# A change to a kernel

A Trainium2 kernel in raw Bass. Each change is traced through the code before it is run; then its result is given, and at the end why.

## The inputs

From the reference program:

~~~python
kernel_name = 'mk_seq_postln_d2_jaxref_r8_b3adc5'
~~~

The reference program's inputs, by name, type and shape:

~~~text
L0_attn_x: float32 [4, 1024, 128]
L0_attn_W_in: float32 [512, 128]
L0_attn_conv_w: float32 [256, 1, 4]
L0_attn_conv_b: float32 [256]
L0_attn_W_x: float32 [33, 256]
L0_attn_W_dt: float32 [256, 1]
L0_attn_b_dt: float32 [256]
L0_attn_A_log: float32 [256, 16]
L0_attn_D_param: float32 [256]
L0_attn_W_out: float32 [128, 256]
L0_ffn_gate_w: float32 [16, 128]
L0_ffn_w_gate_up: float32 [16, 128, 128]
L0_ffn_w_down: float32 [16, 64, 128]
L0_ffn_shared_w_gate: float32 [352, 128]
L0_ffn_shared_w_up: float32 [352, 128]
L0_ffn_shared_w_down: float32 [128, 352]
L0_ffn_shared_gate_w: float32 [1, 128]
L1_attn_W_ih: float32 [80, 128]
L1_attn_W_hh: float32 [80, 20]
L1_attn_b_ih: float32 [80]
L1_attn_b_hh: float32 [80]
L1_attn_W_mu: float32 [3, 20]
L1_attn_b_mu: float32 [3]
L1_attn_W_sig: float32 [1, 20]
L1_attn_b_sig: float32 [1]
L1_ffn_router_w: float32 [4, 128, 4]
L1_ffn_router_b: float32 [4, 4]
L1_ffn_ln_g: float32 [4, 4, 128]
L1_ffn_ln_b: float32 [4, 4, 128]
L1_ffn_w1: float32 [4, 4, 128, 512]
L1_ffn_b1: float32 [4, 4, 512]
L1_ffn_w2: float32 [4, 4, 512, 128]
L1_ffn_b2: float32 [4, 4, 128]
~~~

## The kernel

This version passes the check below. Parts that the changes do not touch are left out, as marked.

~~~python
from contextlib import ExitStack
import concourse.bass as bass
from concourse import mybir
F32 = mybir.dt.float32
BF16 = mybir.dt.bfloat16
ALU = mybir.AluOpType
ACT = mybir.ActivationFunctionType
P = 128
B, T, D = 4, 1024, 128
TAPS = 4
DI, S = 256, 16
NB = DI // P
HALF = 512
NH = T // HALF
CH = 128
NCH = T // CH
CT = B * CH
E0, F0, SH = 16, 64, 352
SB = -(-SH // P)
U0 = E0 * F0 // P + SB
PE_ = 20
L, E1, F1 = 4, 4, 512
FB = F1 // P
EPS = 1e-5
NEVER = -3.0e38
def program(nc, A, out):
    dram = lambda n: A[n]
    with ExitStack() as top:
        def sbuf(name, shape, dt=F32, ctx=top):
            return ctx.enter_context(nc.sbuf_tensor(name, shape, dt))
        def psum(name, shape, dt=F32, ctx=top):
            return ctx.enter_context(nc.psum_tensor(name, shape, dt))
        def sem(name):
            return top.enter_context(nc.semaphore(name))
        X = sbuf("X", [P, B, TAPS - 1 + T])
# ... lines 36 to 40 left out
def mamba(nc, A, ctx, X, ident, sem):
    def sbuf(name, shape, dt=F32):
        return ctx.enter_context(nc.sbuf_tensor(name, shape, dt))
    PAD = TAPS - 1
# ... lines 45 to 79 left out
    acc_y = ctx.enter_context(nc.psum_tensor("acc_y", [P, NB, NH, HALF], F32))
    acc_b = ctx.enter_context(nc.psum_tensor("acc_b", [P, NH, HALF], F32))
    acc_c = ctx.enter_context(nc.psum_tensor("acc_c", [P, NH, HALF], F32))
# ... lines 83 to 115 left out
    NS = NB * S
    with nc.Block() as block:
# ... lines 118 to 158 left out
            def conv(b):
                for h in range(NH):
                    mm = nc.tensor.matmul(acc_c[:, h, :], w_in[:, P:2 * P],
                                          X[:, bass.ds(b, 1), PAD + h * HALF:PAD + (h + 1) * HALF],
                                          start=True, stop=True)
                mm.then_inc(in_done, 1)
                for h in range(NH):
                    for k in range(TAPS):
                        mm = nc.tensor.matmul(acc_b[:, h, :], w_tap[:, k, :],
                                              X[:, bass.ds(b, 1), k + h * HALF:k + (h + 1) * HALF],
                                              start=(k == 0), stop=(k == TAPS - 1))
                mm.then_inc(conv_done, 1)
            def project(b):
                def z(j, acc):
                    for h in range(NH):
                        mm = nc.tensor.matmul(acc[:, h, :], w_in[:, DI + j * P:DI + (j + 1) * P],
                                              X[:, bass.ds(b, 1), PAD + h * HALF:PAD + (h + 1) * HALF],
                                              start=True, stop=True)
                    mm.then_inc(z_done, 1)
# ... lines 178 to 195 left out
                def b_rows(s_, first):
                    if not first:
                        pe.wait_ge(b_copied, b * (S + 2) + s_ + 1)
                    for h in range(NH):
                        mm = nc.tensor.matmul(acc_b[:, h, :], pick[:, bass.ds(s_, 1), :],
                                              parts[:, h * HALF:(h + 1) * HALF], start=True, stop=True)
                    mm.then_inc(b_done, 1)
                def c_rows(s_):
                    pe.wait_ge(weighed_done, b * NS + s_ * 2 + 2)
                    for h in range(NH):
                        mm = nc.tensor.matmul(acc_c[:, h, :], pick[:, bass.ds(s_ + S, 1), :],
                                              parts[:, h * HALF:(h + 1) * HALF], start=True, stop=True)
                    mm.then_inc(c_done, 1)
# ... lines 209 to 232 left out
            def leave(b):
                for h in range(NH):
                    for j in range(NB):
                        mm = nc.tensor.matmul(acc_y[:, 0, h, :], w_out[:, j, :], du[:, j, h * HALF:(h + 1) * HALF],
                                              start=(j == 0), stop=(j == NB - 1))
                    mm.then_inc(out_done, 1)
# ... lines 239 to 252 left out
        def _(act):
            act.wait_ge(loaded, 13 * 16)
            nc.scalar.activation(a_exp[:, :, :], a_log[:, :, :], ACT.Exp).then_inc(a_exp_done, 1)
            with act.Fori(0, B) as b:
# ... lines 257 to 275 left out
                def b_copy(s_, slot, first):
                    act.wait_ge(b_done, b * (S + 2) + s_ + 1)
                    if not first:
                        act.wait_ge(drive_done, b * NS + s_ * 2 + 1)
                    nc.scalar.copy(b_row[:, slot, :], acc_b[:, :, :].rearrange("p h t -> p (h t)")).then_inc(b_copied, 1)
                b_copy(0, 0, True)
                act.preload_act_table(ACT.Exp)
# ... lines 283 to 294 left out
        def _(dve):
# ... lines 296 to 301 left out
            for j in range(NB):
                nc.vector.tensor_scalar(d_diag[:, j, :], ident[:, :], d_par[:, j:j + 1], None, ALU.mult).then_inc(prep, 1)
            dve.sem_inc(scan_done, 2 * NB)
            dve.sem_inc(drive_done, 3)
            dve.sem_inc(b_copied, 1)
            dve.sem_inc(weighed_done, 2)
            dve.sem_inc(summed, 2)
            dve.sem_inc(x_added, 1)
            def conv(b):
                v = acc_c[:, :, :].rearrange("p h t -> p (h t)")
                dve.wait_ge(in_done, b + 1)
                nc.vector.tensor_scalar(conv1[:, :], v, conv_w1[:, TAPS - 1:TAPS], None, ALU.mult).then_inc(taps_done, 1)
                for lag in range(1, TAPS):
                    dve.wait_ge(taps_done, b * TAPS + lag)
                    nc.vector.scalar_tensor_tensor(out=conv1[:, lag:], in0=v[:, 0:T - lag],
                                                   scalar=conv_w1[:, TAPS - 1 - lag:TAPS - lag], in1=conv1[:, lag:],
                                                   op0=ALU.mult, op1=ALU.add).then_inc(taps_done, 1)
            def project(b):
                dve.wait_ge(ssm_done, b + 1)
# ... lines 321 to 330 left out
                for j, acc in ((0, acc_y[:, 1, :, :]), (1, acc_b[:, :, :])):
                    dve.wait_ge(soft_abs, b * NB + (j + 1))
                    nc.vector.tensor_scalar(delta[:, j, :], acc.rearrange("p h t -> p (h t)"), b_dt[:, j:j + 1], 0.0,
                                            ALU.add, ALU.max).then_inc(dt_taken, 1)
                    dve.wait_ge(soft_exp, b * NB + (j + 1))
                    nc.vector.tensor_scalar(t_abs[:, j, :], t_exp[:, j, :], 1.0, None, ALU.add).then_inc(soft_inc, 1)
                    dve.wait_ge(soft_inc, b * NB + (j + 1))
                    nc.vector.scalar_tensor_tensor(out=t_abs[:, j, :], in0=t_abs[:, j, :], scalar=-1.0, in1=t_exp[:, j, :],
                                                   op0=ALU.add, op1=ALU.subtract).then_inc(soft_step, 1)
            def scan(b):
                for j in range(NB):
                    dve.wait_ge(soft_fixed, b * NB + (j + 1))
                    dve.wait_ge(soft_ln, b * NB + (j + 1))
                    nc.vector.tensor_tensor(delta[:, j, :], delta[:, j, :], t_ln[:, j, :], ALU.add).then_inc(delta_done, 1)
                    dve.wait_ge(delta_done, b * NB + (j + 1))
                    nc.vector.tensor_tensor(du[:, j, :], delta[:, j, :], xd[:, j, :], ALU.mult).then_inc(du_done, 1)
                with dve.Fori(0, S // 2) as sp_:
                    for k in range(2):
                        for j in range(NB):
# ... lines 350 to 353 left out
                            nc.vector.tensor_tensor_scan(state[:, j, :], decay[:, NB * k + j, :], drive[:, NB * k + j, :], 0.0,
                                                         ALU.mult, ALU.add).then_inc(scan_done, 1)
                        for j in range(NB):
                            n = b * NS + sp_ * 4 + (2 * k + j)
# ... lines 358 to 368 left out
            def leave(b):
                for h in range(NH):
                    x_h = X[:, bass.ds(b, 1), PAD + h * HALF:PAD + (h + 1) * HALF].rearrange("p o t -> p (o t)")
                    dve.wait_ge(out_done, b * NH + (h + 1))
                    nc.vector.tensor_tensor(x_h, x_h, acc_y[:, 0, h, :], ALU.add).then_inc(x_added, 1)
            conv(0)
            project(0)
# ... lines 376 to 382 left out
def after_mamba(nc, A, ctx, X, ident, sem, out):
    def sbuf(name, shape, dt=F32):
        return ctx.enter_context(nc.sbuf_tensor(name, shape, dt))
    def psum(name, shape, dt=F32):
        return ctx.enter_context(nc.psum_tensor(name, shape, dt))
    ones = sbuf("ones", [P, P])
    scratch = sbuf("scratch", [P, 1])
    mean_w = sbuf("mean_w", [P, P])
    minus_half = sbuf("minus_half", [P, B])
    w_router0 = sbuf("w_router0", [P, E0])
# ... lines 393 to 408 left out
    crest0 = sbuf("crest0", [P, B, E0])
    combT0 = sbuf("combT0", [96, CT], BF16)
    share = sbuf("share", [P, CT])
    res0 = sbuf("res0", [P, CT])
    mid_x = sbuf("mid_x", [P, CT])
    x2 = sbuf("x2", [P, CT])
    xtok = sbuf("xtok", [P, NCH, B, D])
    silu = sbuf("silu", [P, CT])
    hid0 = sbuf("hid0", [P, CT])
    hid0w = sbuf("hid0w", [P, 2, CT])
    w_ih = sbuf("w_ih", [P, P])
    w_hh = sbuf("w_hh", [PE_ + 2, P])
    hist = sbuf("hist", [PE_ + 2, B, CH + 1])
    hprev = sbuf("hprev", [PE_ + 2, B, CH])
    gate_t = sbuf("gate_t", [P, B])
    cand = sbuf("cand", [32, B])
    keep = sbuf("keep", [64, B])
    add_c = sbuf("add_c", [64, B])
    cell = sbuf("cell", [64, B])
    cell_t = sbuf("cell_t", [96, B])
    w_mu = sbuf("w_mu", [PE_ + 2, 4])
    w_mub = sbuf("w_mub", [PE_ + 2, 4, P])
    steps = sbuf("steps", [P, 2, T])
    icol = sbuf("icol", [P, NCH])
    causal = sbuf("causal", [P, (2 * NCH - 1) * CH], BF16)
    mw = sbuf("mw", [P, 2, CT])
    mdrive = sbuf("mdrive", [P, CT])
    mu = sbuf("mu", [P, B, CH + 1])
    esig = sbuf("esig", [P, CT])
    at_a = sbuf("at_a", [P, CT])
    at_b = sbuf("at_b", [P, CT])
    xl = sbuf("xl", [P, 2, CT])
    xhat = sbuf("xhat", [P, CT])
    comb_b = sbuf("comb_b", [P, E1, CT])
    hid1 = sbuf("hid1", [P, 2, CT])
    weighted = sbuf("weighted", [P, 2, CT])
    at_z, at_q, at_w, at_m, at_s = weighted, xhat, hid1, comb_b, xl
    ss = sbuf("ss", [P, B])
    rnorm = sbuf("rnorm", [P, B])
    rtok = sbuf("rtok", [P, B, D])
    stats = sbuf("stats", [P, B, 6])
    mv = sbuf("mv", [P, B, 2])
    vtok = sbuf("vtok", [P, B])
    rstd_t = sbuf("rstd_t", [P, B])
    ntok = sbuf("ntok", [P, B, D])
    w1 = sbuf("w1", [P, L * E1, F1])
    w2 = sbuf("w2", [P, L * E1 * FB, D])
    w_router1 = sbuf("w_router1", [P, L * E1])
    b_router1 = sbuf("b_router1", [P, L, B, E1])
    ln_g = sbuf("ln_g", [P, L * E1])
    ln_b = sbuf("ln_b", [P, L * E1])
    b1 = sbuf("b1", [P, L * E1 * FB])
    b1f = sbuf("b1f", [P, L * E1 * FB])
    b2 = sbuf("b2", [P, L * E1])
    pick1 = sbuf("pick1", [96, E1, P], BF16)
    logit1 = sbuf("logit1", [P, B, 16])
    left1 = sbuf("left1", [P, B, 16])
    top1 = sbuf("top1", [P, B, 8])
    mid1 = sbuf("mid1", [P, B, 1])
    arg1 = sbuf("arg1", [P, B, E1])
    tanh1 = sbuf("tanh1", [P, B, E1])
    half1 = sbuf("half1", [P, B, E1])
    mask1 = sbuf("mask1", [P, B, E1])
    comb1 = sbuf("comb1", [P, B, E1])
    comb3_1 = sbuf("comb3_1", [P, B, 96], BF16)
    crest1 = sbuf("crest1", [P, B, E1])
    combT1 = sbuf("combT1", [96, CT], BF16)
    x3 = sbuf("x3", [P, CT])
    result = sbuf("result", [P, CT])
    p_gates = psum("p_gates", [P, B, CH])
    p_hid = psum("p_hid", [P, 2, CT])
    p_acc1 = psum("p_acc1", [P, CT])
    p_misc1 = psum("p_misc1", [P, CT])
    p_gate = psum("p_gate", [P, CT])
    p_up = psum("p_up", [P, CT])
    p_acc0 = psum("p_acc0", [P, CT])
    class Norm:
        def __init__(self, name, misc, small, centred, square):
            self.misc, self.small = misc, small
            self.centred, self.square = centred, square
            self.var = sbuf(name + "_var", [P, B])
            self.rstd = sbuf(name + "_rstd", [P, B])
            self.src_ready = sem(name + "_src_ready")
            self.mean_done = sem(name + "_mean_done")
            self.centred_done = sem(name + "_centred_done")
            self.square_done = sem(name + "_square_done")
# ... lines 495 to 499 left out
    n0 = Norm("n0", p_gate, p_up, hid0, silu)
    n1 = Norm("n1", p_misc1, p_acc1, mdrive, esig)
    loaded = sem("r_loaded")
    loaded_w = sem("r_loaded_w")
# ... lines 504 to 549 left out
    sq_done = sem("a_sq_done")
    ss_summed = sem("a_ss_summed")
    ss_done = sem("a_ss_done")
    rn_done = sem("a_rn_done")
    rt_done = sem("a_rt_done")
    st_done = sem("a_st_done")
    mv_done = sem("a_mv_done")
    vt_done = sem("a_vt_done")
    rs_done = sem("a_rs_done")
    nt_done = sem("a_nt_done")
    x3t_done = sem("a_x3t_done")
    g_logit = sem("f1_logit")
    g_arg = sem("f1_arg")
    g_tanh = sem("f1_tanh")
    g_step = sem("f1_step")
    g_comb = sem("f1_comb")
    g_combT = sem("f1_combT")
    g_combT_taken = sem("f1_combT_taken")
    g_rows = sem("f1_rows")
    g_rows_taken = sem("f1_rows_taken")
    g_h = sem("f1_h")
    g_gelu = sem("f1_gelu")
    g_weighted = sem("f1_weighted")
    g_summed = sem("f1_summed")
    g_y = sem("f1_y")
    g_x = sem("f1_x")
    NL = L + 1
    UN = E1 * FB
    tile = lambda t, j: t[:, j * P:(j + 1) * P]
    flat = lambda t: t.rearrange("p b t -> p (b t)")
    def norm_pe(nm, n, src, extra=None):
        pe = nc.tensor
        pe.wait_ge(nm.src_ready, n + 1)
        nc.tensor.matmul(nm.misc[:, :], mean_w[:, :], src, start=True, stop=True).then_inc(nm.mean_done, 1)
        if extra is not None:
            extra()
        yield
        yield
        pe.wait_ge(nm.square_done, n + 1)
        for j in range(B):
            mm = nc.tensor.matmul(nm.small[:, 448 + j:449 + j], tile(nm.square, j), mean_w[:, 0:1],
                                  start=True, stop=True)
        mm.then_inc(nm.var_done, 1)
        yield
        yield
        pe.wait_ge(nm.rstd_done, n + 1)
        for j in range(B):
            mm = nc.tensor.matmul(tile(nm.misc, j), nm.rstd[:, j:j + 1].to_broadcast([P, P]), ident[:, :],
                                  start=True, stop=True)
        mm.then_inc(nm.rstd_rows, 1)
        yield
    def norm_act(nm, n):
        yield
        nc.scalar.wait_ge(nm.centred_done, n + 1)
        nc.scalar.activation(nm.square[:, :], nm.centred[:, :], ACT.Square).then_inc(nm.square_done, 1)
        yield
        yield
        yield
        yield
    def norm_dve(nm, n, src, dst):
        dve = nc.vector
        dve.wait_ge(nm.mean_done, n + 1)
        nc.vector.tensor_tensor(nm.centred[:, :], src, nm.misc[:, :], ALU.subtract).then_inc(nm.centred_done, 1)
        yield
        yield
        dve.wait_ge(nm.var_done, n + 1)
        nc.vector.tensor_scalar(nm.var[:, :], nm.small[:, 448:448 + B], EPS, None, ALU.add).then_inc(nm.var_taken, 1)
        yield
        yield
        dve.wait_ge(nm.rstd_rows, n + 1)
        dve.wait_ge(nm.centred_done, n + 1)
        nc.vector.tensor_tensor(dst, nm.centred[:, :], nm.misc[:, :], ALU.mult).then_inc(nm.out_done, 1)
        yield
    def norm_pool(nm, n):
        yield
        yield
        nc.gpsimd.wait_ge(nm.var_taken, n + 1)
        nc.gpsimd.tensor_tensor(nm.rstd[:, :], nm.var[:, :], minus_half[:, :], ALU.pow).then_inc(nm.rstd_done, 1)
        yield
        yield
        yield
    def choose_dve(n, E, W, bank, bias, logit, left, top, mid, arg, half, mask, comb, tanh_, comb3, crest, s_logit, s_step, s_arg, s_tanh, s_comb):
        dve = nc.vector
        dve.wait_ge(s_logit, n + 1)
        found = bank[:, 0:B * E].rearrange("p (b e) -> p b e", b=B)
        if bias is None:
            nc.vector.tensor_copy(logit[:, :, 0:E], found).then_inc(s_step, 1)
        else:
            nc.vector.tensor_tensor(logit[:, :, 0:E], found, bias, ALU.add).then_inc(s_step, 1)
        dve.wait_ge(s_step, n * 9 + 1)
        nc.vector.memset(scratch[:, :], 0.0)
        for j in range(B):
# ... lines 642 to 644 left out
        dve.wait_ge(s_step, n * 9 + 2)
        nc.vector.tensor_tensor(mid[:, :, :], top[:, :, 0:1], top[:, :, 1:2], ALU.add).then_inc(s_step, 1)
        dve.wait_ge(s_step, n * 9 + 3)
        nc.vector.scalar_tensor_tensor(out=arg[:, :, :], in0=mid[:, :, :].to_broadcast([P, B, E]), scalar=-0.5,
                                       in1=logit[:, :, 0:E], op0=ALU.mult, op1=ALU.add).then_inc(s_arg, 1)
        nc.vector.memset(top[:, :, 2:8], -NEVER).then_inc(s_step, 1)
        dve.wait_ge(s_step, n * 9 + 4)
# ... lines 652 to 657 left out
        dve.wait_ge(s_tanh, n + 1)
        nc.vector.tensor_scalar(half[:, :, :], tanh_[:, :, :], 0.5, 0.5, ALU.mult, ALU.add)
        dve.wait_ge(s_step, n * 9 + 5)
        nc.vector.tensor_tensor(mask[:, :, :], left[:, :, 0:E], logit[:, :, 0:E], ALU.not_equal).then_inc(s_step, 1)
# ... lines 662 to 671 left out
    def choose_act(n, arg, tanh_, s_arg, s_tanh):
        nc.scalar.wait_ge(s_arg, n + 1)
        nc.scalar.activation(tanh_[:, :, :], arg[:, :, :], ACT.Tanh).then_inc(s_tanh, 1)
    def layer0_pe(q):
# ... lines 676 to 679 left out
        yield
        yield from norm_pe(n0, 2 * q, res0[:, :])
        if isinstance(q, int) and q == 0:
            pe.wait_ge(loaded, 15 * 16)
        pe.wait_ge(n0.out_done, 2 * q + 1)
        for j in range(B):
            mm = nc.tensor.matmul(p_up[:, j * E0:(j + 1) * E0], tile(mid_x, j), w_router0[:, :], start=True, stop=True)
        mm.then_inc(logit_done, 1)
        yield
        nc.tensor.matmul(p_gate[:, :], w_share[:, :].to_broadcast([P, P]), mid_x[:, :], start=True, stop=True)\
            .then_inc(share_done, 1)
        for _ in range(3):
# ... lines 692 to 699 left out
        for u in range(U0):
            n = q * U0 + u
            if u:
                pe.wait_ge(hidw_done, n)
            nc.tensor.matmul(p_gate[:, :], w_gate[:, u, :], mid_x[:, :], start=True, stop=True).then_inc(gate_done, 1)
            yield
            nc.tensor.matmul(p_up[:, :], w_up[:, u, :], mid_x[:, :], start=True, stop=True).then_inc(up_done, 1)
            yield
            if u < E0 // 2:
                pe.wait_ge(act0_done, n + 1)
                nc.tensor.matmul(p_gate[:, :], pair[:, u, :], combT0[:, :], start=True, stop=True)\
                    .then_inc(rows_done, 1)
            if u:
                nc.tensor.matmul(p_acc0[:, :], w_down[:, u - 1, :], hid0w[:, (u - 1) % 2, :],
                                 start=(u == 1), stop=False).then_inc(down_done, 1)
            yield
        pe.wait_ge(hidw_done, (q + 1) * U0)
        nc.tensor.matmul(p_acc0[:, :], w_down[:, U0 - 1, :], hid0w[:, (U0 - 1) % 2, :],
                         start=False, stop=True).then_inc(down_done, 1)
        yield
        yield from norm_pe(n0, 2 * q + 1, res0[:, :])
        pe.wait_ge(n0.out_done, 2 * q + 2)
        for j in range(B):
            mm = nc.tensor.transpose(p_up[:, j * P:(j + 1) * P], tile(x2, j), ident[:, :])
        mm.then_inc(xt_done, 1)
    def layer0_act(q):
        act = nc.scalar
        yield
        yield from norm_act(n0, 2 * q)
        yield
        act.wait_ge(share_done, q + 1)
# ... lines 731 to 735 left out
        act.wait_ge(combT_done, q + 1)
        nc.scalar.copy(combT0[:, :], p_up[0:96, :].bitcast(BF16)[:, 0:CT]).then_inc(combT_taken, 1)
        yield
        for u in range(U0):
# ... lines 740 to 744 left out
        yield
        yield from norm_act(n0, 2 * q + 1)
        act.wait_ge(xt_done, q + 1)
        if not isinstance(q, int) or q > 1:
            act.wait_ge(ss_done, q - 1)
        nc.scalar.copy(xtok[:, bass.ds(q, 1), :, :].rearrange("p o b d -> p (o b d)"), p_up[:, :]).then_inc(xt_ready, 1)
    def layer0_dve(q):
        dve = nc.vector
        nc.vector.tensor_copy(res0[:, :].rearrange("p (b t) -> p b t", b=B), X[:, :, bass.ds(q * CH + (TAPS - 1), CH)])\
            .then_inc(n0.src_ready, 1)
        yield
        yield from norm_dve(n0, 2 * q, res0[:, :], mid_x[:, :])
        yield from choose_dve(q, E0, E0, p_up, None, logit0, left0, top0, mid0, arg0, half0, mask0, comb0, tanh0, comb3_0, crest0,
                              logit_done, r_step, arg_done, tanh_done, comb_done)
        yield
        dve.wait_ge(share_tanh, q + 1)
        nc.vector.tensor_scalar(share[:, :], share[:, :], 0.25, 0.25, ALU.mult, ALU.add).then_inc(share_ready, 1)
        yield
        for u in range(U0):
# ... lines 764 to 768 left out
            nc.vector.scalar_tensor_tensor(out=hid0[:, :], in0=silu[:, :], scalar=1.0, in1=p_gate[:, :],
                                           op0=ALU.add, op1=ALU.mult).then_inc(act0_done, 1)
            dve.wait_ge(act0_done, n + 1)
            dve.wait_ge(up_done, n + 1)
# ... lines 773 to 777 left out
            if u < E0 // 2:
                dve.wait_ge(rows_done, q * (E0 // 2) + u + 1)
                weight = p_gate[:, :]
            else:
                dve.wait_ge(share_ready, q + 1)
                weight = share[:, :]
# ... lines 784 to 786 left out
        if not isinstance(q, int) or q:
            dve.wait_ge(in_gates, q)
        nc.vector.tensor_tensor(res0[:, :], mid_x[:, :], p_acc0[:, :], ALU.add).then_inc(n0.src_ready, 1)
        yield
        yield from norm_dve(n0, 2 * q + 1, res0[:, :], x2[:, :])
    ATT, LAYER = 25, UN + 7
    FOLD = 19 + 3 * U0
    def layer1_pe(q):
        pe = nc.tensor
        pe.wait_ge(h_saved, q + 1)
        if not isinstance(q, int) or q:
            pe.wait_ge(n1.out_done, q * NL)
        for g in range(4):
            if g >= 2:
                pe.wait_ge(mup_taken, q * 4 + (g - 1))
            nc.tensor.matmul(p_hid[:, g % 2, :], w_mub[:, g, :], hprev[:, :, :], start=True, stop=True).then_inc(mup_done, 1)
            yield
        for _ in range(6):
            yield
        pe.wait_ge(xt_ready, q + 1)
        pe.wait_ge(esig_done, q + 1)
        for i in range(NCH):
            pe.wait_ge(wm_done, q * NCH + i + 1)
            for j in range(B):
                mm = nc.tensor.matmul(tile(p_acc1, j), tile(at_m[:, i % 2, :], j), xtok[:, i, j, :],
                                 start=(i == 0 and j == 0), stop=False, skip_group_check=True)
            mm.then_inc(ctx_part, 1)
            yield
        pe.wait_ge(ws_done, (q + 1) * NCH)
        for j in range(B):
            mm = nc.tensor.matmul(p_misc1[:, j:j + 1], tile(at_s[:, 1, :], j), ones[:, 0:1], start=True, stop=True)
        mm.then_inc(ss_summed, 1)
        for _ in range(6):
            yield
        pe.wait_ge(nt_done, q + 1)
        for j in range(B):
            mm = nc.tensor.transpose(tile(p_misc1, j), ntok[:, j, :], ident[:, :])
        mm.then_inc(x3t_done, 1)
        yield
        for l in range(L):
            n = q * L + l
            src = x3[:, :] if l == 0 else xl[:, l % 2, :]
            def logits():
                for j in range(B):
                    mm = nc.tensor.matmul(p_hid[:, 0, j * E1:(j + 1) * E1], tile(src, j),
                                          w_router1[:, l * E1:(l + 1) * E1], start=True, stop=True)
                mm.then_inc(g_logit, 1)
            ln = norm_pe(n1, q * NL + l, src, logits)
            for s_ in range(5):
                next(ln)
                if s_ == 4:
                    pe.wait_ge(g_comb, 2 * n + 2)
                    for j in range(B):
                        mm = nc.tensor.transpose(p_hid[0:96, 1, :].bitcast(BF16)[:, j * P:(j + 1) * P],
                                                 comb3_1[:, j, :], ident_b[:, :])
                    mm.then_inc(g_combT, 1)
                yield
            pe.wait_ge(n1.out_done, q * NL + l + 1)
            for v in range(UN + 2):
                if v < E1:
                    if v == 0:
                        pe.wait_ge(g_combT_taken, n + 1)
                    else:
                        pe.wait_ge(g_rows_taken, n * E1 + v)
                    nc.tensor.matmul(p_misc1[:, :], pick1[:, v, :], combT1[:, :], start=True, stop=True)\
                        .then_inc(g_rows, 1)
                if v < UN:
                    if v >= 2:
                        pe.wait_ge(g_gelu, n * UN + v - 1)
                    nc.tensor.matmul(p_hid[:, v % 2, :], w1[:, l * E1 + v // FB, (v % FB) * P:(v % FB + 1) * P], xhat[:, :],
                                     start=True, stop=True).then_inc(g_h, 1)
                if v >= 2:
                    w = v - 2
                    e, f = w // FB, w % FB
                    pe.wait_ge(g_gelu, n * UN + w + 1)
                    if f == 0 and e == 1:
                        pe.wait_ge(g_rows_taken, (n + 1) * E1)
                    if f == 0 and e >= 2:
                        pe.wait_ge(g_weighted, n * E1 + e - 1)
                    nc.tensor.matmul((p_acc1, p_misc1)[e % 2][:, :], w2[:, (l * E1) * FB + w, :], hid1[:, w % 2, :],
                                     start=(f == 0), stop=(f == FB - 1)).then_inc(g_y, 1)
                yield
        yield from norm_pe(n1, q * NL + L, xl[:, L % 2, :])
    def layer1_act(q):
        act = nc.scalar
        for _ in range(3):
            yield
        act.wait_ge(mup_done, q * 4 + 4)
        nc.scalar.activation(esig[:, :], p_hid[:, 1, :], ACT.Exp, scale=-1.0).then_inc(esig_done, 1)
        for _ in range(4):
            yield
        for i in range(NCH):
            act.wait_ge(z_done, q * NCH + i + 1)
            if i:
                act.wait_ge(w_done, q * NCH + i)
            nc.scalar.activation(at_q[:, :], at_z[:, i % 2, :], ACT.Square).then_inc(q_done, 1)
            if i >= 2:
                act.wait_ge(wm_done, q * NCH + i - 1)
            act.wait_ge(q_done, q * NCH + i + 1)
            nc.scalar.activation(at_w[:, i % 2, :], at_q[:, :], ACT.Exp, scale=-1.0).then_inc(w_done, 1)
            yield
        for _ in range(9):
            yield
        act.wait_ge(x3t_done, q + 1)
        nc.scalar.copy(x3[:, :], p_misc1[:, :]).then_inc(n1.src_ready, 1)
        yield
        for l in range(L):
            n = q * L + l
            ln = norm_act(n1, q * NL + l)
            for s_ in range(5):
                next(ln)
                if s_ == 2:
                    choose_act(n, arg1, tanh1, g_arg, g_tanh)
                if s_ == 4:
                    act.wait_ge(g_combT, n + 1)
                    nc.scalar.copy(combT1[:, :], p_hid[0:96, 1, :].bitcast(BF16)[:, 0:CT]).then_inc(g_combT_taken, 1)
                yield
            for v in range(UN + 2):
                if v < E1:
                    act.wait_ge(g_rows, n * E1 + v + 1)
                    nc.scalar.copy(comb_b[:, v, :], p_misc1[:, :]).then_inc(g_rows_taken, 1)
                if v < UN:
                    act.wait_ge(g_h, n * UN + v + 1)
                    if v >= 2:
                        act.wait_ge(g_y, n * UN + v - 1)
                    nc.scalar.activation(hid1[:, v % 2, :], p_hid[:, v % 2, :], ACT.Gelu,
                                         bias=b1f[:, l * UN + v:l * UN + v + 1]).then_inc(g_gelu, 1)
                yield
        yield from norm_act(n1, q * NL + L)
    def layer1_dve(q):
        dve = nc.vector
        dve.wait_ge(mup_done, q * 4 + 1)
        nc.vector.tensor_scalar(mw[:, 0, :], p_hid[:, 0, :], 0.0, None, ALU.max).then_inc(mup_taken, 1)
        yield
        dve.wait_ge(mup_done, q * 4 + 2)
        nc.vector.tensor_scalar(mw[:, 1, :], p_hid[:, 1, :], 0.0, 1.0 / T, ALU.max, ALU.mult).then_inc(mup_taken, 1)
        yield
        dve.wait_ge(mup_done, q * 4 + 3)
        nc.vector.scalar_tensor_tensor(out=mdrive[:, :].rearrange("p (b t) -> p b t", b=B),
                                       in0=p_hid[:, 0, :].rearrange("p (b t) -> p b t", b=B), scalar=0.0,
                                       in1=steps[:, 0:1, bass.ds(q * CH, CH)].to_broadcast([P, B, CH]),
                                       op0=ALU.max, op1=ALU.mult).then_inc(mup_taken, 1)
        nc.vector.tensor_copy(mu[:, :, 0:1], mu[:, :, CH:CH + 1]).then_inc(mup_taken, 1)
        yield
        dve.wait_ge(mup_taken, q * 4 + 4)
        nc.vector.tensor_tensor(mdrive[:, :], mdrive[:, :], mw[:, 1, :], ALU.add).then_inc(m_step, 1)
        yield
        dve.wait_ge(m_step, q * 3 + 1)
        for j in range(B):
            mm = nc.vector.tensor_tensor_scan(mu[:, j, 1:CH + 1], tile(mw[:, 0, :], j), tile(mdrive, j), mu[:, j, 0:1],
                                              ALU.mult, ALU.add)
        mm.then_inc(mu_done, 1)
        dve.wait_ge(esig_done, q + 1)
        nc.vector.tensor_scalar(mw[:, 1, :], esig[:, :], 1.0, 0.5 ** 0.5, ALU.add, ALU.mult).then_inc(m_step, 1)
        yield
        dve.wait_ge(m_step, q * 3 + 2)
# ... lines 943 to 970 left out
        dve.wait_ge(ss_summed, q + 1)
        nc.vector.tensor_scalar(ss[:, :], p_misc1[:, 0:B], 1e-24, None, ALU.max).then_inc(ss_done, 1)
        yield
        yield
        dve.wait_ge(rn_done, q + 1)
        dve.wait_ge(xt_ready, q + 1)
        for j in range(B):
            mm = nc.vector.scalar_tensor_tensor(out=rtok[:, j, :], in0=tile(p_acc1, j), scalar=rnorm[:, j:j + 1],
                                                in1=xtok[:, bass.ds(q, 1), j, :].rearrange("p o d -> p (o d)"),
                                                op0=ALU.mult, op1=ALU.add)
        mm.then_inc(rt_done, 1)
        yield
        dve.wait_ge(rt_done, q + 1)
        for j in range(B):
            mm = nc.vector.bn_stats(stats[:, j, :], rtok[:, j, :])
        mm.then_inc(st_done, 1)
        dve.wait_ge(st_done, q + 1)
        nc.vector.memset(scratch[:, :], 0.0)
        for j in range(B):
            mm = nc.vector.bn_aggr(mv[:, j, :], stats[:, j, :])
        mm.then_inc(mv_done, 1)
        dve.wait_ge(mv_done, q + 1)
        nc.vector.tensor_scalar(vtok[:, :], mv[:, :, 1:2].rearrange("p b o -> p (b o)"), EPS, None, ALU.add).then_inc(vt_done, 1)
        yield
        yield
        dve.wait_ge(rs_done, q + 1)
        for j in range(B):
            mm = nc.vector.tensor_scalar(ntok[:, j, :], rtok[:, j, :], mv[:, j, 0:1], rstd_t[:, j:j + 1],
                                         ALU.subtract, ALU.mult)
        mm.then_inc(nt_done, 1)
        yield
        yield
        for l in range(L):
            n = q * L + l
            src = x3[:, :] if l == 0 else xl[:, l % 2, :]
            ln = norm_dve(n1, q * NL + l, src, xhat[:, :])
            ch = choose_dve(n, E1, 8, p_hid[:, 0, :], b_router1[:, l, :, :], logit1, left1, top1, mid1, arg1, half1, mask1, comb1, tanh1, comb3_1, crest1,
                            g_logit, g_step, g_arg, g_tanh, g_comb)
            for s_ in range(5):
                next(ln)
                next(ch, None)
                yield
            grown = xl[:, (l + 1) % 2, :]
            for v in range(UN + 2):
                e, f = v // FB - 1, v % FB
                if f == 1 and e >= 0:
                    m = n * E1 + e
                    dve.wait_ge(g_y, n * UN + (e + 1) * FB)
                    dve.wait_ge(g_rows_taken, m + 1)
                    nc.vector.scalar_tensor_tensor(out=weighted[:, e % 2, :], in0=(p_acc1, p_misc1)[e % 2][:, :],
                                                   scalar=b2[:, l * E1 + e:l * E1 + e + 1], in1=comb_b[:, e, :],
                                                   op0=ALU.add, op1=ALU.mult).then_inc(g_weighted, 1)
                    dve.wait_ge(g_weighted, m + 1)
                    if e:
                        dve.wait_ge(g_summed, m)
                    ins = nc.vector.tensor_tensor(grown, grown if e else src, weighted[:, e % 2, :], ALU.add).then_inc(g_summed, 1)
                    if e == E1 - 1:
                        dve.wait_ge(g_summed, m + 1)
                        dve.sem_inc(n1.src_ready, 1)
                if l == L - 1 and v == 2 * FB + 2:
                    dve.wait_ge(g_summed, n * E1 + 2)
                    nc.vector.tensor_tensor(grown, grown, x3[:, :], ALU.add).then_inc(g_x, 1)
                    dve.wait_ge(g_x, q + 1)
                yield
        if not isinstance(q, int) or q:
            dve.wait_ge(stored, q * 16)
        yield from norm_dve(n1, q * NL + L, xl[:, L % 2, :], result[:, :])
    def layer1_pool(q):
        pool = nc.gpsimd
        for _ in range(8):
            yield
        for i in range(NCH):
            pool.wait_ge(wm_done, q * NCH + i + 1)
            square, total = at_s[:, 0, :], at_s[:, 1, :]
            if i:
                pool.wait_ge(ws_done, q * NCH + i)
            nc.gpsimd.tensor_tensor(square if i else total, at_m[:, i % 2, :], at_m[:, i % 2, :],
                                    ALU.mult).then_inc(sq_done, 1)
            pool.wait_ge(sq_done, q * NCH + i + 1)
            if i:
                nc.gpsimd.tensor_tensor(total, total, square, ALU.add).then_inc(ws_done, 1)
            else:
                pool.sem_inc(ws_done, 1)
            yield
        yield
        yield
        pool.wait_ge(ss_done, q + 1)
        nc.gpsimd.tensor_tensor(rnorm[:, :], ss[:, :], minus_half[:, :], ALU.pow).then_inc(rn_done, 1)
        yield
        yield
        yield
        pool.wait_ge(vt_done, q + 1)
# ... lines 1063 to 1065 left out
        for l in range(L + 1):
            yield from norm_pool(n1, q * NL + l)
            for _ in range(LAYER - 5):
                yield
    def layer0_pool(q):
        yield
        yield from norm_pool(n0, 2 * q)
        for _ in range(6 + 3 * U0):
            yield
        yield from norm_pool(n0, 2 * q + 1)
    def lstm_pe(i):
        pe = nc.tensor
        pe.wait_ge(n0.out_done, 2 * i + 2)
        if not isinstance(i, int) or i:
            pe.wait_ge(h_carried, i + 2)
            pe.wait_ge(cand_done, i * CH)
            pe.wait_ge(act_done, i * CH)
        else:
            pe.wait_ge(h_carried, 2)
        nc.tensor.matmul(p_gates[:, :, :], w_ih[:, :], x2[:, :].rearrange("p (b t) -> p b t", b=B),
                         start=True, stop=False, skip_group_check=True).then_inc(in_gates, 1)
        for t in range(CH):
            if t:
                pe.wait_ge(h_done, i * CH + t)
            nc.tensor.matmul(p_gates[:, :, t:t + 1], w_hh[:, :], hist[:, :, t:t + 1],
                             start=False, stop=False, skip_group_check=True).then_inc(gates_done, 1)
            yield
    def lstm_act(i):
        act = nc.scalar
        for t in range(CH):
            n = i * CH + t
            act.wait_ge(gates_done, n + 1)
            nc.scalar.activation(gate_t[0:96, :], p_gates[0:96, :, t:t + 1].rearrange("p b o -> p (b o)"), ACT.Tanh,
                                 scale=0.5).then_inc(act_done, 1)
            nc.scalar.activation(cand[:, :], p_gates[96:128, :, t:t + 1].rearrange("p b o -> p (b o)"), ACT.Tanh)\
                .then_inc(cand_done, 1)
            act.wait_ge(cell_done, n + 1)
            nc.scalar.activation(cell_t[64:64 + PE_, :], cell[32:32 + PE_, :], ACT.Tanh, scale=0.5).then_inc(cell_tanh, 1)
            yield
    def lstm_dve(i):
        dve = nc.vector
        for t in range(CH):
            n = i * CH + t
            dve.wait_ge(act_done, n + 1)
            nc.vector.scalar_tensor_tensor(out=keep[32:32 + PE_, :], in0=gate_t[32:32 + PE_, :], scalar=1.0,
                                           in1=cell[32:32 + PE_, :], op0=ALU.add, op1=ALU.mult).then_inc(keep_done, 1)
            dve.wait_ge(cand_done, n + 1)
            nc.vector.scalar_tensor_tensor(out=add_c[32:32 + PE_, :], in0=gate_t[0:PE_, :], scalar=1.0,
                                           in1=cand[0:PE_, :], op0=ALU.add, op1=ALU.mult).then_inc(keep_done, 1)
            dve.wait_ge(keep_done, 2 * n + 2)
            nc.vector.scalar_tensor_tensor(out=cell[32:32 + PE_, :], in0=keep[32:32 + PE_, :], scalar=0.5,
                                           in1=add_c[32:32 + PE_, :], op0=ALU.mult, op1=ALU.add).then_inc(cell_done, 1)
            dve.wait_ge(cell_tanh, n + 1)
            nc.vector.scalar_tensor_tensor(out=hist[0:PE_, :, t + 1:t + 2], in0=gate_t[64:64 + PE_, :].rearrange("p (b o) -> p b o", o=1),
                                           scalar=1.0, in1=cell_t[64:64 + PE_, :].rearrange("p (b o) -> p b o", o=1),
                                           op0=ALU.add, op1=ALU.mult).then_inc(h_done, 1)
            yield
        dve.wait_ge(h_done, (i + 1) * CH)
# ... lines 1124 to 1127 left out
    def fold_pe():
        for _ in range(FOLD):
            yield
        nc.tensor.wait_ge(loaded_w, (8 + B) * 16)
        for k in range(L * UN):
            mm = nc.tensor.matmul(p_hid[:, 0, k:k + 1], w1[:, k // FB, (k % FB) * P:(k % FB + 1) * P],
                                  ln_b[:, k // FB:k // FB + 1], start=True, stop=True)
            if k == L * UN - 1:
                mm.then_inc(fold_done, 1)
            if k % 2:
                yield
    def fold_dve():
        dve = nc.vector
        for _ in range(FOLD):
            yield
        dve.wait_ge(loaded_w, (8 + B) * 16)
        for _ in range(L * UN // 2):
            yield
        dve.wait_ge(fold_done, 1)
        nc.vector.tensor_tensor(b1f[:, :], b1[:, :], p_hid[:, 0, 0:L * UN], ALU.add).then_inc(prep_v, 1)
        for k in range(L * E1):
            yield
            nc.vector.tensor_scalar(w1[:, k, :], w1[:, k, :], ln_g[:, k:k + 1], None, ALU.mult).then_inc(prep_v, 1)
    def weave(lstm, layer1, layer0, fold=None):
        slot = 0
        live = {"lstm": lstm, "layer1": layer1, "layer0": layer0, "fold": fold}
        live = {k: g for k, g in live.items() if g is not None}
        while live:
            for k in list(live):
                heavy = slot >= ATT and (slot - ATT) % LAYER >= 6 and (slot - ATT) % LAYER < LAYER - 1
                if k == "layer0" and layer1 is not None and heavy and slot < CH:
                    continue
                if next(live[k], live) is live:
                    del live[k]
            slot += 1
    with nc.Block() as block:
        @block.sync
        def _(sp):
# ... lines 1166 to 1171 left out
            sp.dma_start(steps[:, :, :].rearrange("p k t -> p (k t)"),
                         A["c_steps"].rearrange("(o k) t -> o (k t)", o=1).to_broadcast([P, 2 * T])).then_inc(loaded, 16)
            for dst, name in ((w1[:, :, :], "w1T"), (w2[:, :, :], "w2T"), (w_router1[:, :], "w_router1T"),
                              (ln_g[:, :], "ln_gT"), (ln_b[:, :], "ln_bT"),
                              (b1[:, :], "b1T"), (b2[:, :], "b2T"), (pick1[:, :, :], "c_pick1")):
# ... lines 1177 to 1180 left out
            def store(q):
                sp.wait_ge(n1.out_done, (q + 1) * NL)
                sp.dma_start(out[:, :, bass.ds(q * CH, CH)], result[:, :].rearrange("p (b t) -> p b t", b=B)).then_inc(stored, 16)
            with sp.Fori(0, NCH) as q:
# ... lines 1185 to 1187 left out
        def _(pool):
            nc.gpsimd.memset(mean_w[:, :], 1.0 / D).then_inc(prep_p, 1)
            nc.gpsimd.memset(ones[:, :], 1.0).then_inc(prep_p, 1)
            nc.gpsimd.memset(minus_half[:, :], -0.5).then_inc(prep_p, 1)
# ... lines 1192 to 1209 left out
        def _(pe):
            pe.wait_ge(prep_p, 11)
            weave(None, None, layer0_pe(0))
            pe.wait_ge(prep_v, 5)
            weave(lstm_pe(0), None, layer0_pe(1), fold_pe())
            pe.wait_ge(prep_v, 6 + L * E1)
            with pe.Fori(1, NCH - 1) as i:
                weave(lstm_pe(i), layer1_pe(i - 1), layer0_pe(i + 1))
            weave(lstm_pe(NCH - 1), layer1_pe(NCH - 2), None)
            weave(None, layer1_pe(NCH - 1), None)
        @block.scalar
        def _(act):
            act.wait_ge(prep_p, 11)
            weave(None, None, layer0_act(0))
            act.wait_ge(loaded, 15 * 16)
            weave(lstm_act(0), None, layer0_act(1))
            with act.Fori(1, NCH - 1) as i:
                weave(lstm_act(i), layer1_act(i - 1), layer0_act(i + 1))
            weave(lstm_act(NCH - 1), layer1_act(NCH - 2), None)
            weave(None, layer1_act(NCH - 1), None)
# ... lines 1230 to 1246 left out
def kernel(**a):
# ... lines 1248 to 1253 left out
    arrays = {
# ... lines 1255 to 1265 left out
        "c_pick3": np.tile(np.eye(2 * S, 2 * S + 1), (3, 1)).astype(_mybir.dt.np(BF16)),
# ... lines 1267 to 1315 left out
    A, ins = {}, {}
    for name, v in arrays.items():
        v = np.ascontiguousarray(v)
        ins["in_" + name] = v
        A[name] = nc.dram_tensor("in_" + name, v.shape, _mybir.dt.from_np(v.dtype), kind="ExternalInput").ap()
    out = nc.dram_tensor("out_xT", (P, B, T), F32, kind="ExternalOutput").ap()
# ... lines 1322 to 1325 left out
~~~

## The check

Each version is built for the chip and then run in the instruction-level simulator with its race detector on. The run must end, and the outputs must be finite and agree with the reference within bounds. A version can fail by a data race, a semaphore race, a deadlock, NaN or inf, wrong values, a read of memory that it has not written, or a refusal by the build. The simulator fills memory that was never written with NaN and refuses most reads of bytes that still belong to an earlier tile. The race detector takes semaphore waits and drains, with what follows from them, as order. Queue order serves between TensorE's matmuls and transposes, except in the row-tile case below; on another engine it does not order a compute instruction's write after an earlier compute instruction's read, whatever the distance. It also counts as data races, when nothing orders them, two engines on one PSUM bank and 32-partition quadrant, reads included; two matmuls from different row tiles of one tiling mode into one bank and quadrant; and two Pool instructions in which different Q7 cores both read or both write the same 16 partitions, the cores being counted from each operand's start partition. A wait on an engine's compute instruction covers its earlier compute instructions. Most reads of SBUF or PSUM bytes last written under another tensor's name are refused, padding included.

## Change 1, to the kernel above

~~~diff
--- before.py
+++ after.py
@@ -442,6 +442,7 @@
     comb_b = sbuf("comb_b", [P, E1, CT])
     hid1 = sbuf("hid1", [P, 2, CT])
     weighted = sbuf("weighted", [P, 2, CT])
+    part = sbuf("part", [P, CT])
     at_z, at_q, at_w, at_m, at_s = weighted, xhat, hid1, comb_b, xl
     ss = sbuf("ss", [P, B])
     rnorm = sbuf("rnorm", [P, B])
@@ -577,10 +578,14 @@
     UN = E1 * FB
     tile = lambda t, j: t[:, j * P:(j + 1) * P]
     flat = lambda t: t.rearrange("p b t -> p (b t)")
-    def norm_pe(nm, n, src, extra=None):
+    def norm_pe(nm, n, src, extra=None, early=None):
         pe = nc.tensor
-        pe.wait_ge(nm.src_ready, n + 1)
-        nc.tensor.matmul(nm.misc[:, :], mean_w[:, :], src, start=True, stop=True).then_inc(nm.mean_done, 1)
+        if early is None:
+            pe.wait_ge(nm.src_ready, n + 1)
+            nc.tensor.matmul(nm.misc[:, :], mean_w[:, :], src, start=True, stop=True).then_inc(nm.mean_done, 1)
+        else:
+            early()
+            pe.wait_ge(nm.src_ready, n + 1)
         if extra is not None:
             extra()
         yield
@@ -823,6 +828,12 @@
             mm = nc.tensor.transpose(tile(p_misc1, j), ntok[:, j, :], ident[:, :])
         mm.then_inc(x3t_done, 1)
         yield
+        def mean_of_two(n):
+            pe.wait_ge(g_summed, n * E1 - 1)
+            nc.tensor.matmul(p_misc1[:, :], mean_w[:, :], part[:, :], start=True, stop=False, skip_group_check=True)
+            pe.wait_ge(g_weighted, n * E1)
+            nc.tensor.matmul(p_misc1[:, :], mean_w[:, :], weighted[:, (E1 - 1) % 2, :], start=False, stop=True,
+                             skip_group_check=True).then_inc(n1.mean_done, 1)
         for l in range(L):
             n = q * L + l
             src = x3[:, :] if l == 0 else xl[:, l % 2, :]
@@ -831,7 +842,7 @@
                     mm = nc.tensor.matmul(p_hid[:, 0, j * E1:(j + 1) * E1], tile(src, j),
                                           w_router1[:, l * E1:(l + 1) * E1], start=True, stop=True)
                 mm.then_inc(g_logit, 1)
-            ln = norm_pe(n1, q * NL + l, src, logits)
+            ln = norm_pe(n1, q * NL + l, src, logits, (lambda: mean_of_two(n)) if l else None)
             for s_ in range(5):
                 next(ln)
                 if s_ == 4:
@@ -866,7 +877,7 @@
                     nc.tensor.matmul((p_acc1, p_misc1)[e % 2][:, :], w2[:, (l * E1) * FB + w, :], hid1[:, w % 2, :],
                                      start=(f == 0), stop=(f == FB - 1)).then_inc(g_y, 1)
                 yield
-        yield from norm_pe(n1, q * NL + L, xl[:, L % 2, :])
+        yield from norm_pe(n1, q * NL + L, xl[:, L % 2, :], None, lambda: mean_of_two((q + 1) * L))
     def layer1_act(q):
         act = nc.scalar
         for _ in range(3):
@@ -1010,10 +1021,9 @@
                 next(ln)
                 next(ch, None)
                 yield
-            grown = xl[:, (l + 1) % 2, :]
             for v in range(UN + 2):
                 e, f = v // FB - 1, v % FB
-                if f == 1 and e >= 0:
+                if e >= 0 and f == (1 if e == E1 - 1 else 2):
                     m = n * E1 + e
                     dve.wait_ge(g_y, n * UN + (e + 1) * FB)
                     dve.wait_ge(g_rows_taken, m + 1)
@@ -1023,13 +1033,14 @@
                     dve.wait_ge(g_weighted, m + 1)
                     if e:
                         dve.wait_ge(g_summed, m)
-                    ins = nc.vector.tensor_tensor(grown, grown if e else src, weighted[:, e % 2, :], ALU.add).then_inc(g_summed, 1)
-                    if e == E1 - 1:
-                        dve.wait_ge(g_summed, m + 1)
-                        dve.sem_inc(n1.src_ready, 1)
-                if l == L - 1 and v == 2 * FB + 2:
+                    done = e == E1 - 1
+                    nc.vector.tensor_tensor(xl[:, (l + 1) % 2, :] if done else part[:, :], part[:, :] if e else src,
+                                            weighted[:, e % 2, :], ALU.add).then_inc(n1.src_ready if done else g_summed, 1)
+                    if done:
+                        dve.sem_inc(g_summed, 1)
+                if l == L - 1 and v == 2 * FB + 3:
                     dve.wait_ge(g_summed, n * E1 + 2)
-                    nc.vector.tensor_tensor(grown, grown, x3[:, :], ALU.add).then_inc(g_x, 1)
+                    nc.vector.tensor_tensor(part[:, :], part[:, :], x3[:, :], ALU.add).then_inc(g_x, 1)
                     dve.wait_ge(g_x, q + 1)
                 yield
         if not isinstance(q, int) or q:
~~~

### Trace

1. The diff, hunk by hunk.
   - New SBUF tensor `part`, [P, CT] F32, 2 KiB per partition.
   - `norm_pe` gains `early`. With it, `early()` runs first and the wait on `nm.src_ready` follows, in place of the old mean matmul.
   - New `mean_of_two(n)` in `layer1_pe`: two accumulating matmuls into `p_misc1`, from `part` and `weighted[:, 1, :]`, with waits on `g_summed` and `g_weighted` and an increment of `n1.mean_done`.
   - The calls for l = 1..3 and for the final norm pass `mean_of_two`.
   - `layer1_dve`: `grown` is gone; experts 0 to 2 run at f == 2, expert 3 at f == 1. Sums go to `part`, the last to `xl[:, (l + 1) % 2, :]`. That last sum increments `n1.src_ready`; `g_summed` gets a `dve.sem_inc`. The wait `dve.wait_ge(g_summed, m + 1)` is removed.
   - The x3 addition moves to v == 11 and to `part`.

2. Space and initialisation of `part`. The SBUF total cannot be formed because several allocations are left out; growth is 2048 bytes. The first write is e = 0: `part` gets `src + weighted`, since `part[:, :] if e else src` selects src at e = 0. PE reads it only after `g_summed` >= n*E1 - 1, so it is never read unwritten. The moving operands of both matmuls are F32 [P, 512] in SBUF, and a 512-column output is exactly one 2 KiB bank. These are legal.

3. DVE trips with FB = 4, UN = 16, v = 0..17. `e, f = v // FB - 1, v % FB`: e = 0 at v = 6, e = 1 at v = 10, e = 2 at v = 14, e = 3 at v = 17 (17 // 4 - 1 = 3, f = 1). All four occur once. The x3 addition at v = 11 waits `g_summed` >= n*4 + 2, thus after e = 1, and `g_x` is waited on before e = 2. So at l = 3 the third sum already includes x3. The residual total and the mean over `part + weighted[1]` both have the right terms.

4. Semaphore counts. In layer 0 of q = 0, `g_summed` reaches 1, 2, 3 by sums at e = 0, 1, 2. At e = 3 the DVE waits `g_summed` >= 3, then the final sum increments `src_ready`, and the sequencer adds 1, giving 4. In layer 1, e = 1 waits >= 5, which needs the e = 0 sum. `mean_of_two(1)` waits `g_summed` >= 3 and `g_weighted` >= 4; for q = 0's final norm, `mean_of_two(4)` waits 15 and 16. All are reached, so no cycle arises from these. `src_ready` still receives one increment per norm.

5. Does the early `sem_inc` on `g_summed` let a wait pass too soon? The wait of 3 needs only e = 0..2, and before the sem_inc the DVE waited for exactly those. The wait of 5 needs a later sum. No wait has the value 4 as its threshold now, so this closes.

6. Write after read on `part` across layers. The last sum of layer n reads `part`; the next layer's e = 0 writes it. PE waits `nm.src_ready` before `extra()`, which increments `g_logit`, and `choose_dve` waits `s_logit` on the DVE. That chain orders the write after the read. PE's own read of `part` precedes `mean_done`, which `norm_dve` awaits. Closed.

7. `weighted` slots. Slot 0 at e = 2 is rewritten after e = 1's `dve.wait_ge(g_summed, m)`, which covers the e = 0 sum; slot 1 at e = 3 is rewritten after the e = 2 wait. PE's read of slot 1 comes before `mean_done`. Closed.

8. PSUM bank `p_misc1`: who holds it when `mean_of_two` starts? Expert e's output goes to `(p_acc1, p_misc1)[e % 2][:, :]`, so expert 3 uses `p_misc1`. PE issues its last y matmul at v = 17 (w = 15, e = 3, f = 3), incrementing `g_y` to 16 for n = 0. The DVE at v = 17 waits `dve.wait_ge(g_y, n * UN + (e + 1) * FB)`, that is 16, then reads `p_misc1` in the `scalar_tensor_tensor` that increments `g_weighted` to 4.

9. PE goes on to layer 1: `early()` waits `pe.wait_ge(g_summed, n * E1 - 1)` with n = 1, that is 3. Value 3 comes from the e = 2 sum, issued before the expert 3 read. The next line is `nc.tensor.matmul(p_misc1[:, :], mean_w[:, :], part[:, :], start=True, ...)`, which overwrites all of `p_misc1`. Only afterwards comes `pe.wait_ge(g_weighted, n * E1)`, the wait that would cover the DVE's read.

10. Does anything else order that write after the read? The last PE waits before it in program order in `layer1_pe` are `g_gelu`, `g_rows_taken` and `g_weighted` at e >= 2, whose value for e = 3 is n*4 + 2 = 2, expert 1. The lstm and layer 0 generators woven in on PE wait on DVE counts, but at the last weave, `weave(None, layer1_pe(NCH - 1), None)`, none run. There the matmul and the read have no path between them. In the earlier weaves lstm's `h_done` wait might cover an earlier DVE instruction, depending on the slot. At v = 17 DVE issues expert 3 after lstm step t; PE in the next slot waits `h_done` for step t, which precedes the read. No order from that either.

11. The old code made PE wait `src_ready`, reached after the expert 3 read, the sum and its wait. The diff moves the write ahead of that. The Trainium skill's PSUM page says that a TensorE write and a VectorE read on one bank and quadrant at once raise a collision, with no arbitration. Besides this the y of expert 3 can be overwritten before it is consumed.

12. Read after write on `xl`. `norm_dve` waits `mean_done` and then reads `src` in the subtract. `mean_done` now follows only `g_weighted`, not the last sum, and the removed DVE wait was the other guard. With lstm woven in, its `dve.wait_ge(keep_done, 2 * n + 2)` awaits a later DVE instruction and so covers the sum. Without lstm, nothing separates the subtract from the sum. The Trainium skill's VectorE page warns that DRAIN does not make a same-engine read after write safe. The tail of the DVE block is left out, but PE and ACT print that last weave. This is a second unordered pair.

13. Ranking. The `p_misc1` conflict arises first, at q = 0, layer 1, and is present in every layer on every schedule, because the ordering edge does not exist. The `xl` pair comes later. Clobbered values would be a consequence. The forecast is a data race between PE's first mean matmul and the DVE's read of expert 3's output in `p_misc1`.

Verdict before the run: it fails with a data race (chance of passing: 3 in 100).

### Result

The version failed with a data race.

~~~text
PsumBankConflict: PSUM bank conflict (core 0): PE WRITE(p_misc1) and the earlier DVE READ(p_misc1) both use PSUM bank 4, partitions 0-31, and nothing orders them: the earlier instruction is DVE instruction #1338 and engine PE is only synchronized with DVE instructions through #1337.
Prior Instruction I-10301 : DVE TensorScalarPtr wait:S[f1_rows_taken]>=R[DVE_tmp_10298] out=[dt.float32@weighted_set+512:[[1024, 128], [1, 512]]] in=[dt.float32@p_misc1_set:[[512, 128], [1, 512]], dt.float32@b2_set+3:[[16, 128], [1, 1]], dt.float32@comb_b_set+1536:[[2048, 128], [1, 512]]] op0=AluOpType.add reverse0=False op1=AluOpType.mult reverse1=False apply_transpose=False is_tensor_scalar_addr=False is_scalar_tensor_tensor=True is_tensor_tensor_scan=False negate_second_output=False  update:S[f1_weighted]++1
Current Instruction I-2313 :  PE Matmult wait:S[f1_summed]>=R[PE_tmp_2310] out=[dt.float32@p_misc1_set:[[512, 128], [1, 512]]] in=[dt.float32@part_set:[[512, 128], [1, 512]], dt.float32@mean_w_set:[[128, 128], [1, 128]]] start_tensor_calc=True stop_tensor_calc=False tile_size=(128, 128) tile_position=(0, 0) 
~~~

## Trying a fix

Steps 9 and 10 found this fault. PE I-2313 waits `f1_summed`, reaching DVE #1337, and overwrites `p_misc1` while I-10301, #1338, still reads it. This repair puts the `g_weighted` wait before both matmuls. For step 12's `xl` read it adds a DVE wait on `src_ready`.

~~~diff
--- before.py
+++ after.py
@@ -615,4 +615,5 @@
         dve = nc.vector
         dve.wait_ge(nm.mean_done, n + 1)
+        dve.wait_ge(nm.src_ready, n + 1)
         nc.vector.tensor_tensor(nm.centred[:, :], src, nm.misc[:, :], ALU.subtract).then_inc(nm.centred_done, 1)
         yield
@@ -831,6 +832,6 @@
         def mean_of_two(n):
             pe.wait_ge(g_summed, n * E1 - 1)
+            pe.wait_ge(g_weighted, n * E1)
             nc.tensor.matmul(p_misc1[:, :], mean_w[:, :], part[:, :], start=True, stop=False, skip_group_check=True)
-            pe.wait_ge(g_weighted, n * E1)
             nc.tensor.matmul(p_misc1[:, :], mean_w[:, :], weighted[:, (E1 - 1) % 2, :], start=False, stop=True,
                              skip_group_check=True).then_inc(n1.mean_done, 1)
~~~

The count n * E1 on `g_weighted` includes expert 3's read of `p_misc1`, so both mean matmuls follow it, and neither needs the last sum. The added DVE wait covers that sum before the subtract reads `xl`; n + 1 is the count PE already uses. Both counts are reached without a cycle, and no space is added. The remaining risk is a further unordered pair, perhaps on a left-out line, which the first stop hid. Chance of passing: 88 in 100.

The patched version passed the check.

The run confirms that the two waits suffice for the check; it was not run on a chip, and neither hunk was tested alone. The patch cures the fault but gives up the `part` matmul's head start on expert 3's weighting. The `xl` wait could be limited to `n1`, since `n0` still has its `src_ready` wait on PE. "reaching DVE #1337" misreads the message: `g_summed` 3 comes from expert 2's sum at v = 14; #1337 is likely lstm's.

## Why change 1 failed

The check's rule decides it: two engines on one PSUM bank and quadrant, one of them reading, need an order between them. Before the change, PE's wait on `nm.src_ready` before the mean matmul gave that order. The `xl` pair falls under a second rule: queue order on DVE does not by itself make a write visible to a read that follows directly, so that read needs a wait that covers the write, or an explicit drain. On a chip the bank pair can do harm: the Trainium skill's PSUM page says that collisions are not arbitrated.

The trace in hindsight. Step 9 decided it, and its order of waits holds. The recounts hold too: v = 6, 10, 14, 17; waits 3 and 4 for n = 1, 15 and 16 for n = 4.

Step 13's "present in every layer on every schedule" goes beyond its tests: step 10 names layer 0's waits without following them, and parts are left out. The message proves one pair; the final weave has neither lstm nor layer 0.

The result settles step 10's lstm doubt for that pair. Step 12's second fault, the subtract reading `xl` unordered after the last sum, was never seen in a run. The patched version orders the two with `dve.wait_ge(nm.src_ready, n + 1)` in `norm_dve`.

To carry over. When a matmul into a reused PSUM bank is moved ahead of its old wait, find the last access of that bank by another engine, read or write, and check that the order established before the first write, not before a later accumulating one, covers it. Check also what the old wait ordered for other engines through the semaphore that the matmul raises.
